# Extra ScalarE activations and VectorE accumulate operations inserted between the layer-1 shift computation and the layer-1 attention loop, with their semaphore handshake

A Trainium2 kernel in raw Bass, reviewed for correctness before it was run.

## The reference

~~~python
import numpy as np
import jax
import jax.numpy as jnp
def _softmax(x, axis=-1):
    return jax.nn.softmax(x, axis=axis)
def _gelu(x):
    return jax.nn.gelu(x, approximate=True)
def _silu(x):
    return jax.nn.silu(x)
def _sigmoid(x):
    return jax.nn.sigmoid(x)
def _layernorm(x, axis=-1, eps=1e-05):
    m = jnp.mean(x, axis=axis, keepdims=True)
    v = jnp.var(x, axis=axis, keepdims=True)
    return (x - m) / jnp.sqrt(v + eps)
def _scatter_add(tgt, idx, src, axis=0):
    return tgt.at[idx].add(src)
def _segment_sum(src, seg, n):
    return jax.ops.segment_sum(src, seg, n)
kernel_name = 'mk_gnn_resnorm_d1_gnn_r8_7ff9af'
def setup_inputs(seed: int=0):
    np.random.seed(seed)
    _w = jnp.asarray
    def _rec_inputs():
        import jax
        import jax.numpy as jnp
        _gk = jax.random.key(seed)
        x = -0.0002221 + 1 * jax.random.normal(jax.random.fold_in(_gk, 1), (1250, 768), jnp.float32)
        src = jax.random.randint(jax.random.fold_in(_gk, 2), (40000,), 0, 1250, jnp.int32)
        dst = jax.random.randint(jax.random.fold_in(_gk, 3), (40000,), 0, 1250, jnp.int32)
        _o = jnp.argsort(dst, stable=True)
        src = src[_o]
        dst = dst[_o]
        edge_type_3 = jax.random.randint(jax.random.fold_in(_gk, 12), (40000,), 0, 3, jnp.int32)
        return (x, src, dst, edge_type_3)
    x, src, dst, edge_type_3 = _rec_inputs()
    def _L0_gnn_setup():
        import jax, jax.numpy as jnp
        import numpy as np
        NEG_SLOPE = 0.2
        EPS = 1e-16
        N_NODES = 4096
        N_EDGES = 20000
        DIM = 768
        HEADS1 = 4
        OUT1 = DIM // HEADS1
        HEADS2 = 1
        OUT2 = DIM
        N_REL = 3
        def rgat_conv(x, W, q, k, b, src, dst, etype, heads, out_ch, n_nodes):
            xr = jnp.einsum('nd,rdf->rnf', x, W)
            oi = xr[etype, dst]
            oj = xr[etype, src]
            qi = oi @ q
            kj = oj @ k
            alpha = jax.nn.leaky_relu(qi + kj, NEG_SLOPE)
            m = jax.ops.segment_max(alpha, dst, num_segments=n_nodes)
            e = jnp.exp(alpha - m[dst])
            z = jax.ops.segment_sum(e, dst, num_segments=n_nodes)
            a = e / (z[dst] + EPS)
            msg = (a[:, :, None] * oj.reshape(-1, heads, out_ch)).reshape(-1, heads * out_ch)
            out = jax.ops.segment_sum(msg, dst, num_segments=n_nodes)
            return out + b
        key = jax.random.key(seed)
        ks = jax.random.split(key, 12)
        s = 0.02
        return {'x': jax.random.normal(ks[0], (N_NODES, DIM), dtype=jnp.float32), 'edge_index': jax.random.randint(ks[1], (2, N_EDGES), 0, N_NODES, dtype=jnp.int64), 'edge_type': jax.random.randint(ks[2], (N_EDGES,), 0, N_REL, dtype=jnp.int64), 'W1': jax.random.normal(ks[3], (N_REL, DIM, HEADS1 * OUT1), dtype=jnp.float32) * s, 'q1': jax.random.normal(ks[4], (HEADS1 * OUT1, HEADS1), dtype=jnp.float32) * s, 'k1': jax.random.normal(ks[5], (HEADS1 * OUT1, HEADS1), dtype=jnp.float32) * s, 'b1': jnp.zeros((HEADS1 * OUT1,), dtype=jnp.float32), 'W2': jax.random.normal(ks[6], (N_REL, DIM, HEADS2 * OUT2), dtype=jnp.float32) * s, 'q2': jax.random.normal(ks[7], (HEADS2 * OUT2, HEADS2), dtype=jnp.float32) * s, 'k2': jax.random.normal(ks[8], (HEADS2 * OUT2, HEADS2), dtype=jnp.float32) * s, 'b2': jnp.zeros((HEADS2 * OUT2,), dtype=jnp.float32)}
    _L0_gnn_all = _L0_gnn_setup()
    _L0_gnn_in = {k: v for k, v in _L0_gnn_all.items() if k in ('W1', 'q1', 'k1', 'b1', 'W2', 'q2', 'k2', 'b2')}
    del _L0_gnn_all
    return {'x': x, 'src': src, 'dst': dst, 'edge_type_3': edge_type_3, 'L0_gnn_W1': _L0_gnn_in['W1'], 'L0_gnn_q1': _L0_gnn_in['q1'], 'L0_gnn_k1': _L0_gnn_in['k1'], 'L0_gnn_b1': _L0_gnn_in['b1'], 'L0_gnn_W2': _L0_gnn_in['W2'], 'L0_gnn_q2': _L0_gnn_in['q2'], 'L0_gnn_k2': _L0_gnn_in['k2'], 'L0_gnn_b2': _L0_gnn_in['b2']}
def reference(x, src, dst, edge_type_3, L0_gnn_W1, L0_gnn_q1, L0_gnn_k1, L0_gnn_b1, L0_gnn_W2, L0_gnn_q2, L0_gnn_k2, L0_gnn_b2):
    import jax
    import jax.numpy as jnp
    def _L0_gnn_ref(x, edge_index, edge_type, W1, q1, k1, b1, W2, q2, k2, b2):
        import jax, jax.numpy as jnp
        import numpy as np
        NEG_SLOPE = 0.2
        EPS = 1e-16
        N_NODES = 4096
        N_EDGES = 20000
        DIM = 768
        HEADS1 = 4
        OUT1 = DIM // HEADS1
        HEADS2 = 1
        OUT2 = DIM
        N_REL = 3
        def rgat_conv(x, W, q, k, b, src, dst, etype, heads, out_ch, n_nodes):
            xr = jnp.einsum('nd,rdf->rnf', x, W)
            oi = xr[etype, dst]
            oj = xr[etype, src]
            qi = oi @ q
            kj = oj @ k
            alpha = jax.nn.leaky_relu(qi + kj, NEG_SLOPE)
            m = jax.ops.segment_max(alpha, dst, num_segments=n_nodes)
            e = jnp.exp(alpha - m[dst])
            z = jax.ops.segment_sum(e, dst, num_segments=n_nodes)
            a = e / (z[dst] + EPS)
            msg = (a[:, :, None] * oj.reshape(-1, heads, out_ch)).reshape(-1, heads * out_ch)
            out = jax.ops.segment_sum(msg, dst, num_segments=n_nodes)
            return out + b
        src, dst = (edge_index[0], edge_index[1])
        n = x.shape[0]
        h = rgat_conv(x, W1, q1, k1, b1, src, dst, edge_type, HEADS1, OUT1, n)
        h = jax.nn.elu(h)
        out = rgat_conv(h, W2, q2, k2, b2, src, dst, edge_type, HEADS2, OUT2, n)
        return out
    edge_index = jnp.stack([src, dst])
    x = _layernorm(x + _L0_gnn_ref(x, edge_index, edge_type_3, L0_gnn_W1, L0_gnn_q1, L0_gnn_k1, L0_gnn_b1, L0_gnn_W2, L0_gnn_q2, L0_gnn_k2, L0_gnn_b2), axis=-1)
    return x
_drawn_inputs = setup_inputs
def setup_inputs(seed=0):
    import zlib
    import numpy as np
    out = dict(_drawn_inputs(seed))
    spreads = {'L0_gnn_b1': (0.0, 0.1), 'L0_gnn_b2': (0.0, 0.1)}
    factors = {'L0_gnn_W1': 5.506, 'L0_gnn_q1': 8.0, 'L0_gnn_k1': 8.0, 'L0_gnn_q2': 8.0, 'L0_gnn_k2': 8.0}
    for name, (base, spread) in spreads.items():
        noise = np.random.default_rng([zlib.crc32(name.encode()), seed]).standard_normal(out[name].shape)
        drawn = base * np.exp(spread * noise) if base else spread * noise
        out[name] = jnp.asarray(drawn.astype(out[name].dtype))
    for name, factor in factors.items():
        out[name] = (out[name] * factor).astype(out[name].dtype)
    return out
~~~

## The kernel before

This version passed the check below.

Parts that the change does not touch are left out, as marked.

~~~python
from contextlib import ExitStack
import concourse.bass as bass
from concourse import mybir
P = 128
F32 = mybir.dt.float32
F32R = mybir.dt.float32r
BF16 = mybir.dt.bfloat16
I32 = mybir.dt.int32
U32 = mybir.dt.uint32
U16 = mybir.dt.uint16
ALU = mybir.AluOpType
ACT = mybir.ActivationFunctionType
AX = mybir.AxisListType.X
SLOPE = 0.2
Z_EPS = 1e-16
LN_EPS = 1e-5
BIG = 1e30
CODE_DST = 8192
CODE_TYPE = 2048
WIN = 8
RUN = 3
GRAN = 32
def rgat(nc, x, src, dst, etype, W1, q1, k1, b1, W2, q2, k2, b2, out):
    N, F = x.shape
    E = src.shape[0]
    R = W1.shape[0]
    H = q1.shape[1]
    HD = F // H
    KT = F // P
    NT = (N + P - 1) // P
    NP = NT * P
    TAIL = N - (NT - 1) * P
    RS = R * NT
    HP = H // 2
    QC = 2 * R * H
    QC2 = 2 * R
    HF = F // 2
    EP = 125
    EC = E // EP
    NW = NP // WIN
    SW = NW // 2
    WM = RS * WIN
    RUNL = RUN * P
    NROW = E // GRAN
    PADL = RUNL
    XB = 2 * (HD + 1)
    DH = NP // 2
    DT = NT // 2
    XW = F + 2
    assert EP * EC == E and R == 3 and H == 4 and WM * 2 <= 512 and NW <= 2 * P and HD * 2 == HF
    code_d = nc.dram_tensor("code_d", [E + PADL], F32).ap()
    runs_d = nc.dram_tensor("runs_d", [NROW, RUNL], F32).ap()
    xr_d = nc.dram_tensor("xr_d", [RS, 2, P, XB], F32).ap()
    xr2_d = nc.dram_tensor("xr2_d", [RS, P, XW], F32).ap()
    ab_d = nc.dram_tensor("ab_d", [QC, NP], F32).ap()
    ab2_d = nc.dram_tensor("ab2_d", [QC2, NP], F32).ap()
    with ExitStack() as ctx:
        def sb(name, shape, dt=F32):
            return ctx.enter_context(nc.sbuf_tensor(name, shape, dt))
        def sem(name):
            return ctx.enter_context(nc.semaphore(name))
        Ct = sb("Ct", [P, RS, NP], U16)
        xT = sb("xT", [P, KT, NP])
        ident = sb("ident", [P, P])
        onesf = sb("onesf", [P, 2])
        zm = sb("zm", [P, 512], BF16)
        i_m = sb("i_m", [P, WM], BF16)
        i_s = sb("i_s", [P, P], BF16)
        qv1 = sb("qv1", [P, KT, 2 * H])
        qv2 = sb("qv2", [P, KT, 2])
        wqk1 = sb("wqk1", [P, KT, QC])
        wqk2 = sb("wqk2", [P, KT, QC2])
        qk1t = sb("qk1t", [P, NT, QC])
        ks1 = sb("ks1", [P, NT, R * H])
        qk2t = sb("qk2t", [P, NT, QC2])
        ks2 = sb("ks2", [P, NT, R])
        mk1 = sb("mk1", [P, NT, R, H])
        mk2 = sb("mk2", [P, NT, R, 1])
        mx1 = sb("mx1", [P, 4, NT, H])
        mx2 = sb("mx2", [P, 4, NT, 1])
        ab1 = sb("ab1", [P, NT, QC])
        ab2 = sb("ab2", [P, NT, QC2])
        b1b = sb("b1b", [P, F])
        b2b = sb("b2b", [P, F])
        code = sb("code", [P, EC])
        small = sb("small", [P, 64])
        smalli = sb("smalli", [P, 8], U32)
        ARENA = 22432
        ar = sb("arena", [P, ARENA])
        arena_at = nc.sbuf_base - ARENA * 4
        ps = [ctx.enter_context(nc.psum_tensor(f"ps{i}", [P, 512], F32)) for i in range(8)]
# ... lines 92 to 94 left out
        WS = KT * F
# ... lines 96 to 104 left out
        NE = 2 * RUN * SW
# ... lines 106 to 108 left out
        wid = take(NE)
        wrow = take(NW)
        G = take(NW)
        slo = take(NE)
        mcode = take(NE)
        slo_w = edi.bitcast(F32).rearrange("p (w t) -> p w t", t=RUN)
        NOH = 4 * RUN
        oh_s = take(NOH * P // 2).bitcast(BF16).rearrange("p (n s) -> p n s", n=NOH)
        ohs = [oh_s[:, i, :] for i in range(NOH)]
        ohm = [take(WM // 2).bitcast(BF16) for _ in range(NOH)]
        x_sb = Ct[:, :, :].rearrange("p a b -> p (a b)")[:, 0:2 * NT * F].bitcast(F32).rearrange("p (t f) -> p t f", t=NT)
        pos[0] = 2 * WS
        Mk = [take(H * NP).rearrange("p (h d) -> p h d", h=H) for _ in range(2)]
        cneg = [take(NP // 2).bitcast(BF16) for _ in range(2)]
        stg = [take(2 * XB) for _ in range(2)]
        WT = [s[:, 0:F] for s in stg]
        stg1 = [s.rearrange("p (a c) -> p a c", a=2) for s in stg]
        pos[0] = 0
        NX = 5
# ... lines 128 to 138 left out
        WH = KT * HF
# ... lines 140 to 154 left out
        GT = 4
# ... lines 156 to 169 left out
        assert pos[0] <= stg2_at
        names = """edges_in x_in qv_in bias_in consts x_zero code_ready code_out runs_out ranks row_ready rows_in
        off_ready runs_in run_tr flag_sum flag_tot flag_ready x_tr xt_ready wt_tr wt_ready wq_done wq_ready
        qk_done qk_ready oh c_done c_ready fb_built fb_used fb_done fb_free fb_c fb_evac t_done t_evac
        ones_in mk_step mk_cneg mk_tr mk_red ab_ready ab_tr ab_rows ab_out e_ready e2_free a_ready a_used
        h_sum o_sum h_lin h_exp h_ready h_tr ht_ready o_var o_std o_ready o_out chain pool_ready
        x_hi_ready x2_free xb_ready o_norm x_rest w2_in w2_hi_ready w2_ready xt_hi_ready xt_lo_ready""".split()
        S = {n: sem(n) for n in names}
# ... lines 178 to 184 left out
        def layer(H, qv, wqk, qk, ks, mk, mx, ab, C, abd, n):
# ... lines 186 to 188 left out
            return v
        L1 = layer(H, qv1, wqk1, qk1t, ks1, mk1, mx1, ab1, QC, ab_d, 0)
        L2 = layer(1, qv2, wqk2, qk2t, ks2, mk2, mx2, ab2, QC2, ab2_d, 1)
        L1.M, L1.cneg, L1.rows = Mk, cneg, Mk[0][:, 0, :]
        L2.M, L2.cneg, L2.rows = [Mk2, Mk2], cneg2, Mk2[:, 0, :]
        WOFF = [0, 3, 6]
        NU = 2 * RS
        W2_AT = [3, 5]
        MK2_AT, AB2_AT = 47, 54
        GROUPS = [(0, 4), (4, 7), (7, 10)]
        BASE = [0, 0, 6]
        NG1 = 4
        NST = NG1 * RS
        RING = NX
        PAIRS = NW // 2
        LOGITS_AT = R * KT + 2
        T_AT = LOGITS_AT + NT
        MAX_AT = 8
        AB_AT = 12
        MK_AT = 5
        HT_AT = [0, 3, 6]
        HT_OUT_AT = [4, 7, 9]
        XG = 4
        NB_X = 3 * KT
# ... lines 213 to 237 left out
        def _(sp):
# ... lines 239 to 267 left out
            load_w(1)
            for t, a in ((b1b, b1), (b2b, b2)):
                sp.dma_start(t[:, :], a.rearrange("(a f) -> a f", a=1).broadcast_to([P, F])).then_inc(S["bias_in"], 16)
            for n in range(2, 5):
                load_w(n)
# ... lines 273 to 353 left out
        def _(pool):
# ... lines 355 to 357 left out
            nc.gpsimd.affine_select(out=ident[:, :], in_=ident[:, :], compare_op=ALU.not_equal, fill=1.0,
                                    base=0, pattern=[[-1, P]], channel_multiplier=1).then_inc(S["consts"], 1)
            nc.gpsimd.iota(wrow, [[1, NW]], base=0, channel_multiplier=0, **io).then_inc(S["consts"], 1)
            nc.gpsimd.iota(small[:, 0:2], [[SW, 2]], base=0, channel_multiplier=1, **io).then_inc(S["consts"], 1)
            nc.gpsimd.memset(onesf[:, :], 1.0).then_inc(S["consts"], 1)
            nc.gpsimd.iota(wid, [[SW, 2], [0, RUN], [1, SW]], base=0, channel_multiplier=0, **io).then_inc(S["consts"], 1)
            nc.gpsimd.iota(i_m[:, :], [[1, WM]], base=0, channel_multiplier=0, **io).then_inc(S["consts"], 1)
            nc.gpsimd.iota(i_s[:, :], [[1, P]], base=0, channel_multiplier=0, **io).then_inc(S["consts"], 1)
            nc.gpsimd.memset(zm[:, :], 0.0).then_inc(S["consts"], 1)
# ... lines 367 to 380 left out
            for s in range(2):
                nc.gpsimd.memset(stg2[s][:, HF:HF + 2], 1.0).then_inc(S["ones_in"], 1)
            pool.wait_ge(S["bias_in"], 32)
            for g, (t0, t1) in enumerate(GROUPS):
                pool.wait_ge(xres_in, 16 * t1)
                for t in range(t0, t1):
                    m = TAIL if t == NT - 1 else P
                    nc.gpsimd.tensor_tensor(xres[0:m, t - t0, :], xres[0:m, t - t0, :], b2b[0:m, :], ALU.add).then_inc(S["xb_ready"], 1)
        @block.scalar
        def _(act):
            copy = ACT.Copy
            n = 0
            for t0 in range(0, NT, XG):
                for kt in range(KT):
                    w = min(XG, NT - t0) * P
                    act.wait_ge(S["x_tr"], n + 1)
                    nc.scalar.activation(xT[:, kt, t0 * P:t0 * P + w], ps[n % 2][:, 0:w], copy).then_inc(S["xt_ready"], 1)
                    n += 1
            def wq_out(lay, i):
                act.wait_ge(S["wq_done"], lay.n * R * KT + i + 1)
                r, kt = i // KT, i % KT
                o = lay.wqk[:, kt, :].rearrange("p (a r h) -> p a r h", a=2, r=R)[:, :, r, :]
                nc.scalar.activation(o, ps[6 + i % 2][:, 0:2 * lay.H].rearrange("p (a h) -> p a h", a=2), copy).then_inc(S["wq_ready"], 1)
            def wt_out(lay, i):
                act.wait_ge(S["wt_tr"], lay.n * R * KT + i + 1)
                if i >= 2:
                    act.wait_ge(S["wq_done"], lay.n * R * KT + i - 1)
                for b in range(2):
                    last = nc.scalar.activation(WT[i % 2][:, b * HF:(b + 1) * HF], ps[2 + 2 * (i % 2) + b][:, 0:HF], copy)
                last.then_inc(S["wt_ready"], 1)
            def logits(lay):
                act.wait_ge(S["qk_done"], (lay.n + 1) * NT)
                v = ps[6][:, 0:NT * lay.C].rearrange("p (t c) -> p t c", t=NT)
                nc.scalar.activation(lay.qk[:, :, :], v, copy)
                nc.scalar.activation(lay.ks[:, :, :], v[:, :, lay.C // 2:], copy, scale=SLOPE).then_inc(S["qk_ready"], 1)
            def transform_out(n):
                if n == 0:
                    act.wait_ge(S["ones_in"], 2)
                act.wait_ge(S["t_done"], n + 1)
                if n >= 2:
                    act.wait_ge(xr_out[n % 2], 16 * (n // 2))
                for b in range(2):
                    o = stg1[n % 2][:, b, :].rearrange("p (h c) -> p h c", h=2)[:, :, 0:HD]
                    last = nc.scalar.activation(o, ps[2 + 2 * (n % 2) + b][:, 0:HF].rearrange("p (h c) -> p h c", h=2), copy)
                last.then_inc(S["t_evac"], 1)
            act.sem_inc(S["c_ready"], 2)
            for pair in range(PAIRS):
                act.wait_ge(S["c_done"], pair + 3)
                for c in range(2):
                    d = (2 * pair + c) * WIN
                    last = nc.scalar.activation(Ct[:, :, d:d + WIN], ps[pair % 2][:, c * WM:(c + 1) * WM].rearrange("p (a b) -> p a b", b=WIN), copy)
                last.then_inc(S["c_ready"], 1)
                k = pair - 1
                if 0 <= k < R * KT:
                    wt_out(L1, k)
                if 0 <= k - 2 < R * KT:
                    wq_out(L1, k - 2)
                if k == T_AT - 1:
                    logits(L1)
                if k >= T_AT and (k - T_AT) % KT == KT - 1:
                    transform_out((k - T_AT) // KT)
            def ab_rows(lay):
                act.wait_ge(S["ab_tr"], lay.n + 1)
                for b in range(3):
                    w = min(512, NP - 512 * b)
                    last = nc.scalar.activation(lay.rows[0:lay.C, b * 512:b * 512 + w], ps[(0, 1, 6)[b]][0:lay.C, 0:w], copy)
                last.then_inc(S["ab_rows"], 1)
            for n in range((PAIRS - 1 - T_AT) // KT, RS):
                transform_out(n)
            for i in range(2):
                act.wait_ge(xr_out[i], 16 * RS // 2)
            for i in range(R * KT + 1):
                if i < R * KT:
                    wt_out(L2, i)
                if i:
                    wq_out(L2, i - 1)
                if i == AB_AT + 1:
                    ab_rows(L1)
            def ht_out(g, c):
                hp, dh = group1(g)
                a, b = ht_banks(g)
                act.wait_ge(S["h_tr"], 3 * g + c + 1)
                nc.scalar.activation(xT[:, hp * 3 + c, dh * DH:dh * DH + 512], a[:, :], copy, bias=-1.0)
                nc.scalar.activation(xT[:, hp * 3 + c, dh * DH + 512:(dh + 1) * DH], b[:, 0:DH - 512], copy, bias=-1.0).then_inc(S["ht_ready"], 1)
            def exp_min(g):
                act.wait_ge(S["h_lin"], g + 1)
                nc.scalar.activation(hmn, hmn, ACT.Exp).then_inc(S["h_exp"], 1)
            for g in range(NG1):
                hp, dh = group1(g)
                for r in range(R):
                    act.wait_ge(ab_in[r], 16 * (g + 1))
                    for t in range(NT):
                        step = g * RS + r * NT + t
                        act.wait_ge(S["a_used"], step + 1)
                        act.wait_ge(S["e2_free"], step + 1)
                        for h in range(2):
                            col = r * H + hp * 2 + h
                            nc.scalar.activation(e1[t % 5][:, h, :], abr[:, r, h, :], ACT.Exp, bias=qk1t[:, t, col + R * H:col + R * H + 1])
                            last = nc.scalar.activation(e2[t % 2][:, h, :], abr[:, r, 2 + h, :], ACT.Exp, bias=ks1[:, t, col:col + 1])
                        last.then_inc(S["e_ready"], 1)
                        if (r, t) == (0, 7) and g:
                            exp_min(g - 1)
                        if r == R - 1 and t in HT_OUT_AT and g:
                            ht_out(g - 1, HT_OUT_AT.index(t))
            def w2_upper(h, i):
                o = slice(i * WH // 2, (i + 1) * WH // 2)
                act.wait_ge(S["w2_in"], 16 * (h + 1))
                if h >= 2:
                    act.wait_ge(S["t_done"], RS + (h - 1) * NT)
                nc.scalar.activation(w2_hi[h % 2][:, o], w2raw[:, o], copy).then_inc(S["w2_hi_ready"], 1)
            def xt_upper(u):
                if u >= 2:
                    act.wait_ge(S["t_done"], RS + u - 1)
                t = u % NT
                nc.scalar.activation(xt_hi[u % 2][:, :].rearrange("p (k s) -> p k s", k=KT), xT[:, :, t * P:(t + 1) * P], copy).then_inc(S["xt_hi_ready"], 1)
            def unit_out(u):
                act.wait_ge(S["t_done"], RS + u + 1)
                if u == 0:
                    act.wait_ge(S["ones_in"], 4)
                if u >= 2:
                    act.wait_ge(xr_out[u % 2], 16 * (RS // 2 + u // 2))
                nc.scalar.activation(stg2[u % 2][:, 0:HF], ps[2 + u % 2][:, 0:HF], copy).then_inc(S["t_evac"], 1)
            for i in range(2):
                w2_upper(0, i)
            for c in range(3):
                act.wait_ge(S["h_lin"], NG1 + c)
                nc.scalar.activation(hmn[:, :, c * P:(c + 1) * P], hmn[:, :, c * P:(c + 1) * P], ACT.Exp).then_inc(S["h_exp"], 1)
            for c in range(3):
                ht_out(NG1 - 1, c)
            act.wait_ge(S["ht_ready"], 3 * NG1)
            xt_upper(0)
            xt_upper(1)
            logits(L2)
            for u in range(2, NU + 1):
                if u < NU:
                    xt_upper(u)
                    if u % NT in W2_AT and u // NT + 1 < 2 * R:
                        w2_upper(u // NT + 1, W2_AT.index(u % NT))
                if u == 2:
                    unit_out(0)
                unit_out(u - 1)
                if u == AB2_AT + 1:
                    ab_rows(L2)
            def deviations(g, i0, i1):
                act.wait_ge(S["o_var"], GROUPS[g][0] + i1)
                nc.scalar.activation(mv[:, i0:i1, 1], mv[:, i0:i1, 1], ACT.Sqrt).then_inc(S["o_std"], i1 - i0)
            def normalise(g, i):
                t = GROUPS[g][0] + i
                act.wait_ge(S["o_norm"], t + 1)
                nc.scalar.activation(ost[:, i, :], ost[:, i, :], ACT.Identity, bias=mv[:, i, 0:1], scale=mv[:, i, 1:2]).then_inc(S["o_ready"], 1)
            for g, (t0, t1) in enumerate(GROUPS):
                w = (t1 - t0) * P
                for r in range(R):
                    act.wait_ge(ab_in[r], 16 * (NG1 + g + 1))
                    for t in range(NT):
                        step = NST + g * RS + r * NT + t
                        act.wait_ge(S["e2_free"], step + 1)
                        nc.scalar.activation(g1[t % 2][:, 0:w], ab2r[:, r, 0, 0:w], ACT.Exp, bias=qk2t[:, t, R + r:R + r + 1])
                        nc.scalar.activation(g2[t % 2][:, 0:w], ab2r[:, r, 1, 0:w], ACT.Exp, bias=ks2[:, t, r:r + 1]).then_inc(S["e_ready"], 1)
                        act.wait_ge(xr_in[t % NX], 16 * (step // NX + 1))
                        act.wait_ge(S["a_used"], RING + step - 1)
                        nc.scalar.activation(x_hi[t % 2][:, 0:XW], x2ring[t % NX], copy).then_inc(S["x_hi_ready"], 1)
                        if (r, t) == (1, 0) and g:
                            deviations(g - 1, 0, GROUPS[g - 1][1] - GROUPS[g - 1][0])
# ... lines 545 to 553 left out
        def _(pe):
# ... lines 555 to 557 left out
            for s in range(2):
                last = mm(ps[7][0:SW, s:s + 1], G[0:EP, s * SW:(s + 1) * SW], onesf[0:EP, 0:1], start=True, stop=True)
            last.then_inc(S["ranks"], 1)
            n = 0
# ... lines 562 to 642 left out
            pe.wait_ge(S["flag_sum"], 1)
            mm(ps[7][0:1, 0:1], small[:, 8:9], onesf[:, 0:1], start=True, stop=True).then_inc(S["flag_tot"], 1)
            pe.sem_inc(S["c_done"], 2)
            pe.wait_ge(S["xt_ready"], NB_X)
            for pair in range(PAIRS):
                h = pair % 2
                pe.wait_ge(S["oh"], pair + 1)
                pe.wait_ge(S["c_ready"], pair + 1)
                for c in range(2):
                    for t in range(RUN):
                        n = (h * 2 + c) * RUN + t
                        last = mm(ps[h][:, c * WM:(c + 1) * WM], ohs[n], ohm[n], start=t == 0, stop=t == RUN - 1)
                last.then_inc(S["c_done"], 1)
                if pair < R * KT:
# ... lines 657 to 665 left out
            with pe.If(held < E):
                pe.wait_ge(S["c_ready"], NW // 2 + 2)
                with pe.Fori(0, NW) as w:
                    pe.wait_ge(S["fb_free"], w + 1)
                    mm(ps[0][:, 0:WM], zm[:, 0:P], zm[:, 0:WM], start=True, stop=False, skip_group_check=True)
                    with pe.Fori(0, EC // 4) as j:
                        pe.wait_ge(S["fb_built"], w * (EC // 4) + j + 1)
                        for t in range(4):
                            last = mm(ps[0][:, 0:WM], ohs[t][0:EP, :], ohm[t][0:EP, :], start=False, stop=True, skip_group_check=True)
                        last.then_inc(S["fb_used"], 1)
                    last = mm(ps[0][:, 0:WM], zm[:, 0:P], zm[:, 0:WM], start=False, stop=True, skip_group_check=True)
                    last.then_inc(S["fb_done"], 1)
                pe.wait_ge(S["fb_evac"], NW)
            def mk_transpose(lay, u, t):
                u0 = u if lay is L1 else R
# ... lines 681 to 791 left out
        def _(dve):
            V = nc.vector
# ... lines 794 to 801 left out
            dve.wait_ge(S["edges_in"], 48)
            link(V.scalar_tensor_tensor(tmpf[0:EP, :], eti[0:EP, :], float(CODE_TYPE), srci[0:EP, :], ALU.mult, ALU.add))
            link(V.scalar_tensor_tensor(code[0:EP, :], dsti[0:EP, :], float(CODE_DST), tmpf[0:EP, :], ALU.mult, ALU.add))
            dve.sem_inc(S["code_ready"], 1)
            dve.wait_ge(S["consts"], 8)
            link(V.tensor_scalar(wrow, wrow, float(WIN * CODE_DST), None, ALU.mult))
            link(V.tensor_scalar(small[:, 2:4], small[:, 0:2], float(WIN * CODE_DST), None, ALU.mult))
            V.tensor_scalar(G[0:EP, :], wrow[0:EP, :], code[0:EP, 0:1], None, ALU.is_gt).then_inc(S["ranks"], 1)
            dve.wait_ge(S["ranks"], 2)
# ... lines 811 to 813 left out
            for s in range(2):
                link(V.tensor_scalar(tmpf[0:SW, :], rowb[0:SW, s, :], small[0:SW, 2 + s:3 + s], 0.0, ALU.is_lt, ALU.add,
                                     accum_out=small[0:SW, 6 + s:7 + s]))
            link(V.scalar_tensor_tensor(small[0:SW, 10:12], small[0:SW, 4:6], float(EC), small[0:SW, 6:8], ALU.mult, ALU.add))
            link(V.tensor_scalar(small[0:SW, 10:12], small[0:SW, 10:12], float(E - 1), None, ALU.min))
            link(V.tensor_copy(smalli[0:SW, 2:4], small[0:SW, 10:12]))
            V.tensor_scalar(smalli[0:SW, 2:4], smalli[0:SW, 2:4], GRAN.bit_length() - 1, None, ALU.logical_shift_right).then_inc(S["off_ready"], 1)
            def unpack(codes, window, column, source, t0, t1):
# ... lines 822 to 824 left out
                link(V.tensor_scalar(t1, codes, 11, 3, ALU.logical_shift_right, ALU.bitwise_and))
                link(V.scalar_tensor_tensor(column, t1, float(NT - 16), t0, ALU.mult, ALU.add))
                link(V.tensor_scalar(t0, codes, 13, WIN - 1, ALU.logical_shift_right, ALU.bitwise_and))
                link(V.scalar_tensor_tensor(column, column, float(WIN), t0, ALU.mult, ALU.add))
                link(V.tensor_scalar(t0, codes, 16, None, ALU.logical_shift_right))
                link(V.tensor_copy(window, t0))
# ... lines 831 to 833 left out
            link(V.tensor_tensor(f0, f0, wid, ALU.is_equal))
            link(V.scalar_tensor_tensor(mcode, f1, 1.0, f0, ALU.add, ALU.mult))
            link(V.tensor_scalar(mcode, mcode, -1.0, None, ALU.add))
            link(V.tensor_copy(slo_w.rearrange("p (s w) t -> p s t w", s=2), slo.rearrange("p (s t w) -> p s t w", s=2, t=RUN)))
# ... lines 838 to 840 left out
            with dve.Fori(0, 2) as s:
                with dve.Fori(0, SW // 4) as j:
                    for h in range(2):
# ... lines 844 to 848 left out
                        for c in range(2):
                            for t in range(RUN):
                                col = s * (RUN * SW) + j * 4 + (t * SW + h * 2 + c)
                                last = V.tensor_scalar(ohm[(h * 2 + c) * RUN + t], i_m[:, :], mcode[:, bass.ds(col, 1)], None, ALU.is_equal)
                        last.then_inc(S["oh"], 1)
            dve.wait_ge(S["c_ready"], NW // 2 + 2)
            dve.wait_ge(S["flag_ready"], 1)
            held = dve.value_load(smalli[0:1, 4:5], min_val=0, max_val=E)
            with dve.If(held < E):
# ... lines 858 to 861 left out
                dve.sem_inc(S["fb_used"], 1)
                with dve.Fori(0, NW) as w:
                    dve.sem_inc(S["fb_free"], 1)
                    V.tensor_scalar(wid[0:EP, 0:EC], f0[0:EP, 0:EC], float(WIN * CODE_DST), wrow[0:EP, bass.ds(w, 1)], ALU.mult, ALU.is_equal).then_inc(S["fb_c"], 1)
                    dve.wait_ge(S["fb_c"], w * 2 + 1)
                    V.scalar_tensor_tensor(mcode[0:EP, 0:EC], f1[0:EP, 0:EC], 1.0, wid[0:EP, 0:EC], ALU.add, ALU.mult).then_inc(S["fb_c"], 1)
                    with dve.Fori(0, EC // 4) as j:
                        dve.wait_ge(S["fb_c"], w * 2 + 2)
                        dve.wait_ge(S["fb_used"], w * (EC // 4) + j + 1)
                        for t in range(4):
                            V.tensor_scalar(ohs[t][0:EP, :], i_s[0:EP, :], slo[0:EP, bass.ds(j * 4 + t, 1)], None, ALU.is_equal)
                            last = V.tensor_scalar(ohm[t][0:EP, :], i_m[0:EP, :], 1.0, mcode[0:EP, bass.ds(j * 4 + t, 1)], ALU.add, ALU.is_equal)
                        last.then_inc(S["fb_built"], 1)
                    dve.wait_ge(S["fb_done"], w + 1)
                    V.tensor_copy(Ct[:, :, bass.ds(w * WIN, WIN)], ps[0][:, 0:WM].rearrange("p (a b) -> p a b", b=WIN)).then_inc(S["fb_evac"], 1)
                    dve.wait_ge(S["fb_evac"], w + 1)
                fb_links = links[0] - before
            with dve.Else():
                dve.sem_inc(S["chain"], fb_links)
            def maxima(r):
                m = Mk[r % 2]
                def mask(i):
                    if i >= 2:
                        dve.wait_ge(S["mk_step"], (i - 1) * H)
                    V.tensor_scalar(cneg[i % 2], Ct[:, i, :], 0.0, -BIG, ALU.is_equal, ALU.mult).then_inc(S["mk_cneg"], 1)
                mask(r * NT)
                for t in range(NT):
                    i = r * NT + t
                    if t < NT - 1:
                        mask(i + 1)
                    dve.wait_ge(S["mk_cneg"], i + 1)
                    for h in range(H):
                        k = qk1t[:, t, (R + r) * H + h:(R + r) * H + h + 1]
                        if t == 0:
                            last = V.tensor_scalar(m[:, h, :], cneg[i % 2], k, None, ALU.add)
                        else:
                            dve.wait_ge(S["mk_step"], (i - 1) * H + h + 1)
                            last = V.scalar_tensor_tensor(m[:, h, 0:N], cneg[i % 2][:, 0:N], k, m[:, h, 0:N], ALU.add, ALU.max)
                        last.then_inc(S["mk_step"], 1)
            def reduce(lay, u, t):
                u0 = u if lay is L1 else R
                n = lay.side
                i = u0 * NT + t
                dve.wait_ge(S["mk_tr"], i + 1)
                o = lay.mk[:, t, u, :] if lay is L1 else lay.mk[:, t, :, 0]
                V.reduce_max(o, ps[6 + i % 2][:, 0:n * P].rearrange("p (c s) -> p c s", c=n), AX).then_inc(S["mk_red"], 1)
            def shifts(lay):
                dve.wait_ge(S["mk_red"], (R if lay is L1 else R + 1) * NT)
                H_ = lay.H
                q = lay.qk[:, :, 0:R * H_].rearrange("p t (r h) -> p t r h", r=R)
                k = lay.mk
                m, n, o = lay.mx[:, 0], lay.mx[:, 1], lay.mx[:, 2]
                link(V.tensor_tensor(m, q[:, :, 0, :], k[:, :, 0, :], ALU.add))
                for r in range(1, R):
                    link(V.tensor_tensor(n, q[:, :, r, :], k[:, :, r, :], ALU.add))
                    link(V.tensor_tensor(m, m, n, ALU.max))
                link(V.tensor_scalar(n, m, -BIG / 2, None, ALU.is_gt))
                link(V.scalar_tensor_tensor(o, m, SLOPE, m, ALU.mult, ALU.max))
                link(V.tensor_tensor(m, o, n, ALU.mult))
                w = min(2, H_)
                for r in range(R):
                    for hp in range(H_ // w):
                        c = (r * (H_ // w) + hp) * 2 * w
                        qq, mm_ = q[:, :, r, hp * w:(hp + 1) * w], m[:, :, hp * w:(hp + 1) * w]
                        V.tensor_tensor(lay.ab[:, :, c:c + w], qq, mm_, ALU.subtract)
                        last = V.scalar_tensor_tensor(lay.ab[:, :, c + w:c + 2 * w], qq, SLOPE, mm_, ALU.mult, ALU.subtract)
                last.then_inc(S["ab_ready"], 1)
            dve.wait_ge(S["c_ready"], NW // 2 + 2)
            dve.wait_ge(S["qk_ready"], 1)
            maxima(0)
            maxima(1)
            for t in range(NT):
                reduce(L1, 0, t)
            maxima(2)
            for t in range(NT):
                reduce(L1, 1, t)
            for t in range(NT):
                reduce(L1, 2, t)
            shifts(L1)
            dve.sem_inc(S["e2_free"], 2)
            dve.wait_ge(S["bias_in"], 32)
            def attention1(g, r, t):
                hp, dh = group1(g)
                step = r * NT + (g * RS + t)
                dve.wait_ge(S["e_ready"], step + 1)
                V.tensor_tensor(e1[t % 5], e1[t % 5], e2[t % 2], ALU.max).then_inc(S["e2_free"], 1)
                dve.wait_ge(S["e2_free"], step + 3)
                cc = Ct[:, r * NT + t, dh * DH:(dh + 1) * DH].unsqueeze(1) if isinstance(r, int) else \
                    Ct[:, bass.ds(r * NT + t, 1), dh * DH:(dh + 1) * DH]
                V.scalar_tensor_tensor(e1[t % 5], e1[t % 5], 1.0, cc.broadcast_to([P, 2, DH]), ALU.min, ALU.mult).then_inc(S["a_ready"], 1)
            def rows1(g):
                hp, dh = group1(g)
                dve.wait_ge(S["a_used"], RING + (g + 1) * RS)
                if g:
                    dve.wait_ge(S["h_tr"], 3 * g)
                z = small[:, 16:16 + 2 * DT].rearrange("p (t h) -> p t h", h=2)
                for i in range(DT):
                    last = V.tensor_scalar(z[:, i, :], bank1(g, i)[:, 0:XB].rearrange("p (h c) -> p h c", h=2)[:, :, HD], Z_EPS, None, ALU.add)
                link(last)
                link(V.reciprocal(z, z))
                for i in range(DT):
                    for h in range(2):
                        o = h * (HD + 1)
                        last = V.scalar_tensor_tensor(hst[:, i, h * HD:(h + 1) * HD], bank1(g, i)[:, o:o + HD], z[:, i, h:h + 1],
                                                      b1b[:, hp * HF + h * HD:hp * HF + (h + 1) * HD], ALU.mult, ALU.add)
                    last.then_inc(S["h_sum"], 1)
            def elu_lower(g):
                V.tensor_scalar(hmn, hst, 0.0, None, ALU.min).then_inc(S["h_lin"], 1)
            def elu(g):
                dve.wait_ge(S["h_exp"], g + 1)
                V.scalar_tensor_tensor(hst, hst, 0.0, hmn, ALU.max, ALU.add).then_inc(S["h_ready"], 1)
            for g in range(NG1):
                for t in range(NT):
                    if t == 2 and g:
                        rows1(g - 1)
                    if t == 4 and g:
                        dve.wait_ge(S["h_sum"], DT * g)
                        elu_lower(g - 1)
                    if t == 9 and g:
                        elu(g - 1)
                    attention1(g, 0, t)
                with dve.Fori(1, R) as r:
                    for t in range(NT):
                        attention1(g, r, t)
            def w2_lower(h, i):
                o = slice(i * WH // 2, (i + 1) * WH // 2)
                dve.wait_ge(S["w2_hi_ready"], 2 * h + i + 1)
                V.tensor_tensor(w2_lo[h % 2][:, o], w2raw[:, o], w2_hi[h % 2][:, o], ALU.subtract).then_inc(S["w2_ready"], 1)
            def xt_lower(u):
                t = u % NT
                dve.wait_ge(S["xt_hi_ready"], u + 1)
                V.tensor_tensor(xt_lo[u % 2][:, :].rearrange("p (k s) -> p k s", k=KT), xT[:, :, t * P:(t + 1) * P],
                                xt_hi[u % 2][:, :].rearrange("p (k s) -> p k s", k=KT), ALU.subtract).then_inc(S["xt_lo_ready"], 1)
            for i in range(2):
                w2_lower(0, i)
            rows1(NG1 - 1)
            dve.wait_ge(S["h_sum"], DT * NG1)
            for c in range(3):
                o = slice(c * P, (c + 1) * P)
                V.tensor_scalar(hmn[:, :, o], hst[:, :, o], 0.0, None, ALU.min).then_inc(S["h_lin"], 1)
            for c in range(3):
# ... lines 1003 to 1009 left out
            def mask2(i):
                if i >= 2:
                    dve.wait_ge(S["mk_step"], RS * H + i - 1)
                V.tensor_scalar(cneg2[i % 2], Ct[:, i, :], 0.0, -BIG, ALU.is_equal, ALU.mult).then_inc(S["mk_cneg"], 1)
            def maximum2(i):
                r, t = i // NT, i % NT
# ... lines 1016 to 1040 left out
            def attention2(g, r, t):
# ... lines 1042 to 1046 left out
                link(V.tensor_tensor(v, v, g2[t % 2][:, 0:w], ALU.max))
                cc = Ct[:, r * NT + t, t0 * P:t1 * P]
                link(V.scalar_tensor_tensor(v, v, 1.0, cc, ALU.min, ALU.mult))
                dve.wait_ge(S["a_used"], RING + step - 1)
                hi, lo = g_hi[t % 2][:, 0:w], g_lo[t % 2][:, 0:w]
# ... lines 1052 to 1055 left out
                dve.wait_ge(S["chain"], links[0])
                V.tensor_tensor(lo, v, hi, ALU.subtract).then_inc(S["e2_free"], 1)
                dve.wait_ge(S["e2_free"], step + 3)
                dve.sem_inc(S["a_ready"], 1)
            z2 = small[:, 16:16 + GT]
            def rows2(g):
# ... lines 1062 to 1069 left out
                for i in range(t1 - t0):
                    k = TAIL if t0 + i == NT - 1 else P
                    dve.wait_ge(S["xb_ready"], t0 + i + 1)
                    for b in range(2):
                        last = V.scalar_tensor_tensor(ost[0:k, i, b * HF:(b + 1) * HF], bank2(g, i, b)[0:k, 0:HF], z2[0:k, i:i + 1],
                                                      xres[0:k, i, b * HF:(b + 1) * HF], ALU.mult, ALU.add)
                    last.then_inc(S["o_sum"], 1)
                    if g == len(GROUPS) - 1:
# ... lines 1078 to 1090 left out
            def scales(g, i0, i1):
                dve.wait_ge(S["o_std"], GROUPS[g][0] + i1)
                link(V.reciprocal(mv[:, i0:i1, 1], mv[:, i0:i1, 1]))
                V.scalar_tensor_tensor(mv[:, i0:i1, 0], mv[:, i0:i1, 0], -1.0, mv[:, i0:i1, 1], ALU.mult, ALU.mult).then_inc(S["o_norm"], i1 - i0)
            dve.sem_inc(S["x2_free"], NX)
            for g in range(len(GROUPS)):
# ... lines 1097 to 1110 left out
_INS = ["x", "src", "dst", "edge_type_3", "L0_gnn_W1", "L0_gnn_q1", "L0_gnn_k1", "L0_gnn_b1",
        "L0_gnn_W2", "L0_gnn_q2", "L0_gnn_k2", "L0_gnn_b2"]
def kernel(**inputs):
# ... lines 1114 to 1119 left out
    for name in _INS:
        a = _np.ascontiguousarray(inputs[name])
        arrays[f"in_{name}"] = a
        args.append(nc.dram_tensor(f"in_{name}", a.shape, _mybir.dt.from_np(a.dtype), kind="ExternalInput").ap())
    out = nc.dram_tensor("out", inputs["x"].shape, _mybir.dt.float32, kind="ExternalOutput").ap()
# ... lines 1125 to 1128 left out
~~~

## The change

The change exercises instruction forms that could later take over mask and one-hot work. On ScalarE these are Derivative_Erf, Abs and Relu with pointer biases, and a biased, scaled copy from the uint16 count matrix. On VectorE they are `scalar_tensor_tensor` with `accum_out`, once into SBUF and once into PSUM. They write scratch that layer 1 has finished with (`ohm`, `cneg`, `Mk`, `mx1`, `ps[0]`), and `e2_free` is used to make the two engines meet before attention starts, so the output should stay the same.

~~~diff
--- before.py
+++ after.py
@@ -461,8 +461,15 @@
                 a, b = ht_banks(g)
                 act.wait_ge(S["h_tr"], 3 * g + c + 1)
                 nc.scalar.activation(xT[:, hp * 3 + c, dh * DH:dh * DH + 512], a[:, :], copy, bias=-1.0)
                 nc.scalar.activation(xT[:, hp * 3 + c, dh * DH + 512:(dh + 1) * DH], b[:, 0:DH - 512], copy, bias=-1.0).then_inc(S["ht_ready"], 1)
+            act.wait_ge(S["c_ready"], NW // 2 + 2)
+            act.wait_ge(S["e2_free"], 2)
+            nc.scalar.activation(ohm[0][:, 0:240], i_m[:, :], ACT.Derivative_Erf, bias=qk1t[:, 0, 0:1], scale=30.0)
+            nc.scalar.activation(ohm[1][:, 0:240], i_m[:, :], ACT.Abs, bias=qk1t[:, 0, 0:1])
+            nc.scalar.activation(ohm[2][:, 0:240], i_m[:, :], ACT.Relu, bias=onesf[:, 0:1], scale=-1.0)
+            nc.scalar.activation(cneg[0], Ct[:, 0, :], copy, bias=-BIG, scale=2*BIG).then_inc(S["e2_free"], 1)
+            act.wait_ge(S["e2_free"], 3)
             def exp_min(g):
                 act.wait_ge(S["h_lin"], g + 1)
                 nc.scalar.activation(hmn, hmn, ACT.Exp).then_inc(S["h_exp"], 1)
             for g in range(NG1):
@@ -937,10 +944,13 @@
                 reduce(L1, 1, t)
             for t in range(NT):
                 reduce(L1, 2, t)
             shifts(L1)
+            dve.wait_ge(S["bias_in"], 32)
+            link(V.scalar_tensor_tensor(Mk[1][:,0,0:384], b1b[:,0:384], 1.0, b2b[:,0:384], ALU.mult, ALU.mult, accum_out=mx1[:,0,0,0:1]))
+            link(V.scalar_tensor_tensor(ps[0][:,0:384], b1b[:,0:384], 1.0, b2b[:,0:384], ALU.mult, ALU.mult, accum_out=mx1[:,0,0,1:2]))
             dve.sem_inc(S["e2_free"], 2)
-            dve.wait_ge(S["bias_in"], 32)
+            dve.wait_ge(S["e2_free"], 3)
             def attention1(g, r, t):
                 hp, dh = group1(g)
                 step = r * NT + (g * RS + t)
                 dve.wait_ge(S["e_ready"], step + 1)
~~~

## The check

The check is the build for the chip, then a run in the instruction-level simulator with its race detector on. The run must end, and the outputs must be finite and agree with the reference within bounds. The ways it can end:

A. it passes
B. a data race: two accesses to the same memory (SBUF, PSUM or DRAM) that nothing orders, a PSUM bank conflict among them
C. a semaphore race: a wait that different increments can meet, or an increment or clear that is not ordered with a wait and can change what the wait sees
D. deadlock or hang: instructions wait on each other for ever, whether the build finds the cycle, the simulator stops, or the run times out
E. NaN or inf turns up in an output or on the way
F. wrong values: finite, but they differ from the reference by more than the check allows
G. a read of memory that was never written or still holds another tile's data, or an access out of bounds
H. the build refuses the kernel: no space, an operand or instruction that the hardware rules do not allow, or a check of the builder such as low-precision accumulation
I. the chip stops the program with an error

## The review, before the run

**`e2_free` counts (highest risk).** Before the change, `dve.sem_inc(S["e2_free"], 2)` gave two credits for the two `e2` buffers, and each `attention1` step added one through its `tensor_tensor`. The new ScalarE copy into `cneg[0]` adds one more and nothing subtracts it. The later waits are unchanged, so the count entering the loop is 3 instead of 2.

- VectorE, step 0: `dve.wait_ge(S["e2_free"], step + 3)` asks for 3, which already holds. It used to mean that this step's `tensor_tensor` into `e1[t % 5]` had completed. Now `scalar_tensor_tensor` reads `e1` with no wait on its writer. The Trainium skill's VectorE page says the pipeline drain does not make such a same-engine read-after-write safe.
- ScalarE, step 2: `act.wait_ge(S["e2_free"], step + 1)` asks for 3, which holds before VectorE has read `e2[0]` for step 0. The other gate, `a_used`, starts with `RING` = 5 credits and does not help. `e2[0]` can be overwritten while still needed.
- The offset persists into layer 2, where `g1`/`g2` and the `e2_free` wait in `attention2` use the same formulas with `NST` added.

**PSUM bank 0.** `shifts(L1)` ends with `last.then_inc(S["ab_ready"], 1)`. That releases the PE transposes of `ab1`. `ab_rows(L1)` then reads `ps[(0, 1, 6)[b]][0:lay.C, 0:w]`, which for `ps[0]` is partitions 0–23, columns 0–511.

VectorE now writes `ps[0][:,0:384]` after that increment. It waits only on `bias_in` and its own chain. Nothing orders this write against the PE write or the ScalarE read of the same bank. The PE lines are omitted, but `ab_ready` is the only signal `shifts` gives. The Trainium skill's PSUM page makes simultaneous access to one bank and quadrant a collision. Even without an exact overlap in time, the product of biases could replace shift rows for nodes 0–383.

**Arena aliases.** `pos[0] = 0` starts a later layout over the same arena. `Mk[1]` begins at 9216 + 5120 = 14336, and `ohm` lies in the middle of the arena. The attention buffers need roughly 22,400 of 22,432 words by estimate, so these scratch areas are probably shared with `abr`, `e1` or `e2`. The group-0 `abr` load follows `ab_rows` and need not wait for the new writes. The allocation lines are hidden, so this is a further suspicion, not the main case.

**Handshake and deadlock.** VectorE adds 2, ScalarE waits for 2 and adds 1, and both wait for 3. ScalarE reaches the new block after `ab_rows(L1)`, and VectorE needs nothing from ScalarE beyond it first. No cycle is visible. The increments are totally ordered, so this is not chiefly a semaphore race: the waits are deterministic but one too weak.

**Uninitialised reads and bounds.** `b1b` and `b2b` are covered by `bias_in` 32. `Ct` is covered by `c_ready` = 82. `i_m`, `qk1t` and `onesf` are long written. `ohm[i]` holds 240 bf16 values, matching `WM` = 30 × 8. These are safe.

**Numerics.** The scale 2e30 times a small edge count stays within fp32. For large arguments Derivative_Erf underflows to 0. `cneg[0]` and `mx1` have finished their layer-1 use. No NaN source is visible.

**Build.** The PSUM output is fp32 with both tensor inputs in SBUF from partition 0. Non-Copy biases are `[P, 1]` operands. Copy with a float bias already appears in `ht_out`. Derivative_Erf and `accum_out` on `scalar_tensor_tensor` are not shown elsewhere, so some chance of refusal remains.

The least trusted place is the extra `e2_free` increment set against `step + 3` and `step + 1`, closely followed by the VectorE write to `ps[0]`.

A 3%, B 71%, C 7%, D 2%, E 2%, F 4%, G 2%, H 8%, I 1%.

Forecast: B

## The result

The version failed with a data race.

~~~text
RaceCondition: Single-core race (core 0)
WRITE(mx1) without proper synchronization with prior op READ(mx1) which is DVE instruction #789, but this WRITE is only synchronized with DVE instructions through #779.
Prior Instruction I-10288 : DVE TensorScalarPtr out=[dt.float32@ab1_set+18:[[240, 128], [24, 10], [1, 2]]] in=[dt.float32@qk1t_set+8:[[240, 128], [24, 10], [1, 2]], 0.2, dt.float32@mx1_set:[[160, 128], [4, 10], [1, 2]]] op0=AluOpType.mult reverse0=False op1=AluOpType.subtract reverse1=False apply_transpose=False is_tensor_scalar_addr=False is_scalar_tensor_tensor=True is_tensor_tensor_scan=False negate_second_output=False 
Current Instruction I-10292 : DVE TensorScalarPtr wait:S[bias_in]>=32 out=[dt.float32@arena_set+14336:[[22432, 128], [1, 384]], dt.float32@mx1_set:[[160, 128], [1, 1]]] in=[dt.float32@b1b_set:[[768, 128], [1, 384]], 1, dt.float32@b2b_set:[[768, 128], [1, 384]]] op0=AluOpType.mult reverse0=False op1=AluOpType.mult reverse1=False apply_transpose=False is_tensor_scalar_addr=False is_scalar_tensor_tensor=True is_tensor_tensor_scan=False negate_second_output=False  update:S[chain]++1
~~~

## Why

**The fault.** The change adds `link(V.scalar_tensor_tensor(Mk[1][:,0,0:384], b1b[:,0:384], 1.0, b2b[:,0:384], ALU.mult, ALU.mult, accum_out=mx1[:,0,0,0:1]))` directly after `shifts(L1)`. Its accumulator output lands in `mx1`, slice 0, tile 0, head 0. The last loop of `shifts` is still reading that slice.

In `shifts`, `m` is `lay.mx[:, 0]`. The last linked operation is `link(V.tensor_tensor(m, o, n, ALU.mult))`. The loop over `r` and `hp` then issues two operations per trip with no wait and no increment between them. For layer 1, `R` = 3 and `H_ // w` = 2, so there are six trips and twelve operations, all reading `mm_` from slice 0. Only the final one signals, through `last.then_inc(S["ab_ready"], 1)`, and VectorE does not wait on that before the added line.

**The message.** The prior instruction writes `ab1` at offset 18 and reads `qk1t` at offset 8 and `mx1` at offset 0.

- Offset 18 is `c + w`, so `c` = 16.
- `c` = (r × 2 + hp) × 4, which gives r = 2, hp = 0. The `qk1t` offset 8 = r × H agrees.
- It is the second operation of the fifth trip, the tenth of twelve. It is also the last one to read heads 0–1.

If the tenth is #789, consecutive numbering makes the first #780, and #779 is the linked multiply into `m`. That matches "only synchronized with DVE instructions through #779". The current instruction carries only `wait:S[bias_in]>=32`, a wait for DMA data that, by the message, does not cover #789. The two accesses form a write-after-read on one engine.

**Lines that do not matter to this message.** The ScalarE activations and the `e2_free` handshake are not in it. The write into `Mk[1]` is printed as the current instruction's first output (`arena_set+14336`), but the conflict named is on `mx1`. Moving the `bias_in` wait up guards the reads of `b1b` and `b2b`, and neither causes nor prevents the race. The version before had no VectorE write to `mx1` at this point.

**Repair.** No repair is shown. The smallest for this message is `dve.wait_ge(S["ab_ready"], 1)` before the first added `link` (not run). `ab_ready` is raised by the twelfth operation, and the message counts synchronisation "through" an instruction, so that wait should cover #789. It is a real ordering. Sending both accumulators to `mx1[:, 3]` would also avoid the overlap if the lines left out do not use that slice (not run). The second added operation writes head 1 of the same tile. If `link` waits for the first one's `chain` increment, it is already ordered.

**Still open.** Either repair would leave at least two suspicions that this run stopped too early to test.

- The write to `ps[0][:,0:384]` follows the `ab_ready` increment, while `ab_rows(L1)` reads `ps[0]`. The shown lines do not order these two.
- The ScalarE increment leaves `e2_free` at 3 on entry to `attention1`. At step 0, `dve.wait_ge(S["e2_free"], step + 3)` already holds. At step 2, so does ScalarE's `step + 1`.

Deleting the two VectorE operations removes the first suspicion as well as the reported race. For the second, the probe needs its own semaphore, or a handshake that begins from 1 so that the loop still starts at 2. All of this is not run.

## On a chip

Harm from the reported pair looks unlikely: the Trainium skill's PSUM page gives VectorE a strict first-in-first-out queue, two more operations come between the pair, and the model on its VectorE page makes the accumulator's write-out a separate instruction from the main one. The measured hazard on the skill's VectorE page is a read after a write, not a write after a read, so nothing shown settles it.

## The review in hindsight

The letter was right, but the cause named was another one. The step that went wrong is "`cneg[0]` and `mx1` have finished their layer-1 use." It took the end of `shifts(L1)` in program order as the end of its reads.

The visible code shows otherwise. `m` is `lay.mx[:, 0]`, the final loop reads it as `mm_`, and only its last operation increments a semaphore, `ab_ready`, which VectorE never waits on here. The review had quoted that increment for the `ps[0]` argument and applied the rule about unsynchronised work on one engine to `e1`. It did not put the same question to the two `accum_out` targets.

The `e2_free` arithmetic and the missing order on `ps[0]` follow from the shown lines, but the run stopped before testing either.

## What to carry to other kernels

When an instruction is inserted, list every output, `accum_out` included, and find, for each engine, the last instruction that reads or writes those bytes, the same engine included. Then find the wait or explicit drain that covers that instruction: a chain of linked operations orders only up to its last link, and operations issued after it are still open until another wait or an explicit drain covers them. In this run the race detector reported a write after an unsynchronised read on one engine. A wait for a DMA does not by itself order earlier compute on that engine.
